# A change to a kernel

A Trainium2 kernel in raw Bass. Each change is traced through the code before it is run; then its result is given, and at the end why.

## The inputs

From the reference program:

~~~python
kernel_name = 'mk_metaformer_d2_conv_nchw128_r2_aad092'
~~~

The reference program's inputs, by name, type and shape:

~~~text
x: float32 [8, 64, 64, 64]
L0_conv_kernel_base: complex64 [513, 64, 64]
L0_ffn_router_w: float32 [64, 8]
L0_ffn_router_b: float32 [8]
L0_ffn_expert_w: float32 [8, 64, 64]
L0_ffn_expert_b: float32 [8, 64]
L1_conv_kernels: float32 [64, 1, 29, 29]
L1_ffn_router_w: float32 [64, 8]
L1_ffn_router_b: float32 [8]
L1_ffn_expert_w: float32 [8, 64, 64]
L1_ffn_expert_b: float32 [8, 64]
~~~

## The kernel

This version passes the check below. Parts that the changes do not touch are left out, as marked.

~~~python
from contextlib import ExitStack
import numpy as np
import concourse.bass as bass
from concourse import mybir
F32 = mybir.dt.float32
F16 = mybir.dt.float16
I32 = mybir.dt.int32
ALU = mybir.AluOpType
ACT = mybir.ActivationFunctionType
AX = mybir.AxisListType
B, C, H, W = 8, 64, 64, 64
P = 128
MODES = 32
NF = MODES // 2 + 1
NJ = 2 * NF
HI, WI = 8, 16
HB, WB = H // HI, W // WI
NT = HB * WB * B
BO, BP, B2 = 2, 2, 2
BH, BQ = 2, 4
KS = 29
NE = 8
KRING = 3
PITCH = 38
BY, BX = 6, 3
NBLOCK = BY * BX
TAPS = 2412
WINDOW = 1834
CENTRE = 31 * PITCH + 23
TAP_SCALE = 256.0
# ... lines 31 to 51 left out
        high = m.astype(np.float16)
# ... lines 53 to 55 left out
def metaformer(nc, x_chan, x_rows, x_tok, spec_pairs, spec_last, dft, dft16, inv_h, inv_c, ident, ident16,
               experts0, experts1, rank, taps, out):
    ctx = ExitStack()
    with ctx:
        def sb(name, cols, dt=F32):
            return ctx.enter_context(nc.sbuf_tensor(name, [P, cols], dt))
        def sem(name):
            return ctx.enter_context(nc.semaphore(name))
        pair = [ctx.enter_context(nc.psum_tensor(f"pair{i}", [P, 1024], F32)) for i in range(4)]
        bank = [pair[i // 2][:, 512 * (i % 2):512 * (i % 2) + 512] for i in range(8)]
        R1 = sb("R1", NT * C)
        X = sb("X", NT * C)
        R3 = sb("R3", 2 * 64 * P + 8 * P)
        XV = X[:, :].rearrange("p (t c) -> p t c", c=C)
# ... lines 70 to 95 left out
        ident_sb = sb("ident_sb", P)
        ident16_sb = sb("ident16_sb", P, F16)
        work = sb("work", 1480)
        stat = work[:, 0:384].rearrange("p (g k) -> p g k", k=6)
        piece_stat = [work[:, at:at + 384].rearrange("p (g k) -> p g k", k=6) for at in (0, 960)]
        small = [work[:, 384 + 64 * i:448 + 64 * i] for i in range(9)]
        tok_tmp = [work[:, 384 + 64 * i + 32:448 + 64 * i] for i in range(9)]
        wa = work[:, 960:1220].bitcast(F16)
# ... lines 104 to 110 stand in the diff
        prods = [r[:, at:at + 4 * 448].rearrange("p (t k) -> p t k", t=4)
                 for r, at in ((R3, 12288), (R3, 14336), (R1, 10240), (R3, 8192))]
        ident_scaled = inv_h_sb[:, 0:2 * P].bitcast(F32)
        quarter = [R1[:, 512 * i:512 * (i + 1)] for i in (24, 25, 26, 27, 0, 1, 2, 3)]
# ... lines 115 to 119 left out
        eps, minus_half_eps, three_halves, minus_half, eps_c, minus_half_eps_c, minus_half_c, scale_c = (
            rank_sb[:, NE + i:NE + i + 1] for i in range(8))
        taps_f32 = R1[:, 5120:5120 + TAPS]
        taps_16 = R1[:, 7680:7680 + TAPS // 2].bitcast(F16)
        taps_dram = nc.dram_tensor("taps_halves", [2, C, P, WINDOW], F16, kind="Internal")
        bands = [R3[:, WINDOW * i:WINDOW * (i + 1)].bitcast(F16).rearrange("p (s n) -> p s n", s=2)
# ... lines 126 to 138 stand in the diff
        dft_in = sem("dft_in")
# ... lines 140 to 178 left out
        stored = sem("stored")
        raw_in = sem("raw_in")
        weights_step = sem("weights_step")
        ones_ready = sem("ones_ready")
        ident_ready = sem("ident_ready")
        stats_ready = sem("stats_ready")
# ... lines 185 to 191 stand in the diff
        logits_ready = sem("logits_ready")
# ... lines 193 to 195 left out
        y_used = sem("y_used")
        half_ready = sem("half_ready")
        quarter_ready = sem("quarter_ready")
        sum_copied = sem("sum_copied")
        taps_in = sem("taps_in")
# ... lines 201 to 206 stand in the diff
        plane_low = sem("plane_low")
        bands_in = [sem(f"bands_in{i}") for i in range(4)]
        blocks_ready = sem("blocks_ready")
        low_blocks_ready = sem("low_blocks_ready")
        convolved = sem("convolved")
        conv_copied = sem("conv_copied")
        summed = sem("summed")
        CT = 32
        NCHUNK = NT // CT
        NPAIR = CT // 2
        EC = NE * C
# ... lines 218 to 233 stand in the diff
        PARTS_AT = (0, 1, 1, 3, 3, 4, 5, 7)
        SQUARE_AT, EXP_AT, ROOT_AT = 11, 12, 14
# ... lines 236 to 242 left out
        PIECE_STEPS = 10
        UNITS = ((0, 0, 32), (0, 32, 64), (1, 0, 32), (1, 32, 64), (2, 0, 64), (3, 0, 64))
        UNIT_AT = {0: 0, 4: 1, 8: 2, 12: 3, 16: 4, 24: 5}
# ... lines 246 to 251 stand in the diff
        NSTEP, PER_STEP = 8, 17
# ... lines 253 to 294 left out
        def _(sp):
# ... lines 296 to 343 left out
            sp.dma_start(raws_at[0], experts0).then_inc(raw_in, 16)
            sp.wait_ge(inv2, 32)
            for r in BLOCKS:
                sp.dma_start(taps_f32[r], taps).then_inc(taps_in, 16)
# ... lines 348 to 363 stand in the diff
                for i in range(4):
                    sp.wait_ge(blocks_ready, 4 * m + i + 1)
# ... lines 366 to 376 stand in the diff
            else:
                eng.wait_ge(inv2_read_v, g + 1 - sum(o < g for o in POOLED))
        @block.gpsimd
        def _(pool):
# ... lines 381 to 490 left out
            def add_again(layer, k, g):
# ... lines 492 to 494 left out
                if not (isinstance(k, int) and k == 0 and layer == 0):
# ... lines 496 to 501 stand in the diff
                    add_again(layer, k, g)
                    if ahead and g == CENTRE_AT:
                        centre_tokens(layer, k + 3, 1 - q)
                    if ahead and g == VAR_AT:
# ... lines 506 to 544 stand in the diff
                    token_newton(layer, k, k % 2)
# ... lines 546 to 548 left out
                for m in range(2):
                    expert_chunk(layer, 2 * m + 1, 1, True)
                    expert_chunk(layer, 2 * m + 2, 0, True)
                for k in range(5, NCHUNK):
# ... lines 553 to 560 stand in the diff
        @block.vector
        def _(dve):
            def root_step(i, sem, base, mean, rstd, tmp, stats, eps):
                s, dd, q, hv, t = tmp
                dve.wait_ge(sem, base + i)
                if i == 0:
                    dve.tensor_tensor(s, stats[:, :, 1], stats[:, :, 4], ALU.add)
# ... lines 568 to 574 stand in the diff
                    ins = dve.scalar_tensor_tensor(out=t, in0=dd, scalar=0.25, in1=q, op0=ALU.mult, op1=ALU.add)
# ... lines 576 to 611 left out
            def stats_part(layer, k, q, i):
                n = layer * NCHUNK + k
                if i == 0 and not (layer == 0 and isinstance(k, int) and k < 2):
                    dve.wait_ge(tok_step, (n - 2) * TOK_STEPS + 1)
                for t in range(4 * i, 4 * i + 4):
                    last = dve.bn_stats(stat[:, 32 * q + t, :], X[:, bass.ds(k * CT * C + t * C, C)])
                if i == 7:
                    last.then_inc(stats_ready, 1)
# ... lines 620 to 723 left out
            def low_parts(layer, k, j):
# ... lines 725 to 731 stand in the diff
                n = layer * NCHUNK + k
# ... lines 733 to 773 left out
            def weigh_pair(layer, k, q, p):
# ... lines 775 to 780 left out
                dve.tensor_tensor(pr.rearrange("p t (e c) -> p t e c", c=C),
                                  pair[p % 2][:, :].rearrange("p (t e c) -> p t e c", t=2, c=C)[:, :, 0:NE - 1, :],
                                  g.unsqueeze(3).to_broadcast([P, 2, NE - 1, C]), ALU.mult).then_inc(y_used, 1)
            def expert_chunk(layer, k, q, following, normed, ahead):
# ... lines 785 to 825 stand in the diff
                dve.tensor_tensor(low[:, at, :], plane[q].rearrange("p (c t) -> p c t", c=4), high[:, at, :],
                                  ALU.subtract).then_inc(plane_low, 1)
            def unpack(c, i, j):
                dve.wait_ge(bands_in[i], 16 * ((c - i) // 4 + 1) if isinstance(c, int) else 16 * c[1] + 16)
                n = c if isinstance(c, int) else c[0]
                if not isinstance(c, int) or c >= 2:
                    dve.wait_ge(convolved, n - 1)
                dve.tensor_copy(block_words(j, 0), band_words(i, 0)).then_inc(blocks_ready, 1)
            def add_channel(c, i):
                dve.wait_ge(convolved, c + 1)
# ... lines 836 to 850 stand in the diff
                plane_low_part(1, 1)
                with dve.Fori(1, GROUPS // 2) as m:
                    for h in range(2):
                        for i in range(4):
                            unpack((8 * m - 4 + 4 * h + i, 2 * m - 1 + h), i, i % 2)
                            add_channel(8 * m - 6 + 4 * h + i, (i + 2) % 4)
                            if i == 1:
                                plane_low_part(2 * m + h, h)
# ... lines 859 to 869 stand in the diff
                    dve.wait_ge(inv2, g + 1)
# ... lines 871 to 892 left out
            for layer in range(2):
                if layer:
                    for k in range(2):
# ... lines 896 to 913 stand in the diff
                    expert_chunk(layer, 2 * m + 2, 0, True, True, True)
# ... lines 915 to 920 left out
        def _(act):
# ... lines 922 to 1012 left out
            def square_gap(layer, k):
                base = (layer * NCHUNK + k) * TOK_STEPS
                act.wait_ge(tok_step, base + 1)
                act.activation(tok_tmp[3], tok_tmp[1], ACT.Square, scale=4.0).then_inc(tok_step, 1)
            def root_seed(layer, k):
                base = (layer * NCHUNK + k) * TOK_STEPS
                act.wait_ge(tok_step, base + 3)
                act.activation(tok_tmp[4], tok_tmp[3], ACT.Identity, bias=minus_half_eps, scale=-0.5 / C)
                act.activation(tok_tmp[5], tok_tmp[3], ACT.Ln, bias=eps, scale=1.0 / C).then_inc(tok_step, 1)
                act.wait_ge(tok_step, base + 4)
# ... lines 1023 to 1059 stand in the diff
            def exp_second(layer, k):
                n = layer * NCHUNK + k
                act.wait_ge(gate_step, n * GATE_STEPS + 7)
                act.activation(gs[6], gs[1], ACT.Exp, scale=1.0 / SCALE).then_inc(exped, 1)
                act.wait_ge(exped, 2 * n + 1)
                act.activation(gs[3], gs[6], ACT.Identity, bias=rank_sb[:, NE - 1:NE], scale=1.0).then_inc(exped, 1)
# ... lines 1066 to 1074 stand in the diff
                            if wanted and p == NORM_AT[j]:
# ... lines 1076 to 1084 left out
                    if following and p == EXP_AT:
# ... lines 1086 to 1091 stand in the diff
                if not isinstance(c, int) or c >= 2:
                    act.wait_ge(convolved, n - 1)
                act.copy(block_words(j, 1), band_words(i, 1)).then_inc(low_blocks_ready, 1)
            def plane_high_part(g, q):
# ... lines 1096 to 1101 stand in the diff
                    act.wait_ge(inv2, g + 1)
# ... lines 1103 to 1118 left out
            for layer in range(2):
                if layer:
# ... lines 1121 to 1158 stand in the diff
                    with act.Fori(1, GROUPS // 2) as m:
# ... lines 1160 to 1166 left out
        def _(pe):
# ... lines 1168 to 1264 left out
            for g in range(32):
# ... lines 1266 to 1274 left out
                mm.then_inc(inv1, 1)
            pe.wait_ge(inv1_low, 32)
# ... lines 1277 to 1285 stand in the diff
            def route(layer, k, q, j):
                n = layer * NCHUNK + k
                pe.wait_ge(parts_copied, n * 4 + j + 1)
                if j == 0 and not (layer == 0 and isinstance(k, int) and k == 0):
                    pe.wait_ge(gate_step, n * GATE_STEPS)
                for t in range(8 * j, 8 * j + 8):
                    dst = bank[6][:, t * NE:(t + 1) * NE]
                    pe.matmul(dst, u[q][:, t * P:(t + 1) * P], wa[:, EC:EC + NE], start=True, stop=False)
                    mm = pe.matmul(dst, vh[q][:, t * P:(t + 1) * P], wb[:, EC:EC + NE], start=False, stop=True)
                if j == 3:
                    mm.then_inc(logits_ready, 1)
            def expert_pair(layer, k, q, p):
                n = (layer * NCHUNK + k) * NPAIR + p
                if not (isinstance(k, int) and k == 0 and layer == 0 and p < 2):
                    pe.wait_ge(y_used, n - 1)
                for i in range(2):
                    t = 2 * p + i
                    dst = pair[p % 2][:, i * EC:i * EC + EW]
                    pe.matmul(dst, u[q][:, t * P:(t + 1) * P], wa[:, 0:EW], start=True, stop=False)
                    mm = pe.matmul(dst, vh[q][:, t * P:(t + 1) * P], wb[:, 0:EW], start=False, stop=True)
                mm.then_inc(y_ready, 1)
            def sum_octet(layer, k, q, o):
# ... lines 1308 to 1311 left out
                for i in range(2):
# ... lines 1313 to 1318 left out
                    for t in range(8 * o + 4 * i, 8 * o + 4 * i + 4):
                        dst = bank[7][:, C * (t - 8 * o):C * (t - 8 * o + 1)]
                        pe.matmul(dst, u[q][:, t * P:(t + 1) * P], wa[:, EW:EC], start=False, stop=False)
# ... lines 1322 to 1347 stand in the diff
                acc = bank[i][:, 0:NT].rearrange("p (y x b) -> p y x b", y=HB, x=WB)
# ... lines 1349 to 1375 left out
            for layer in range(2):
# ... lines 1377 to 1379 left out
                pe.wait_ge(ones_ready, 2 * (layer + 1))
                pe.wait_ge(ident_ready, 1)
                pe.wait_ge(weights_step, WEIGHT_STEPS * (layer + 1))
# ... lines 1383 to 1397 stand in the diff
                        channel(i, i, 0, False)
# ... lines 1399 to 1404 left out
    low = np.zeros((64, m.shape[1]), np.float32)
    low[0] = low[32] = b
# ... lines 1407 to 1417 left out
    last = kb[f ** 2 + (NF - 1) ** 2].transpose(2, 3, 0, 1)
# ... lines 1419 to 1443 left out
~~~

## The check

Each version is built for the chip and then run in the instruction-level simulator with its race detector on. The run must end, and the outputs must be finite and agree with the reference within bounds. A version can fail by a data race, a semaphore race, a deadlock, NaN or inf, wrong values, a read of memory that it has not written, or a refusal by the build. The simulator fills memory that was never written with NaN and refuses most reads of bytes that still belong to an earlier tile.

## Change 1, to the kernel above

~~~diff
--- before.py
+++ after.py
@@ -104,7 +104,7 @@
         wb = work[:, 1220:1480].bitcast(F16)
         u = [R3[:, 2048 * i:2048 * (i + 1)].bitcast(F16) for i in range(2)]
         vh = [R3[:, 4096 + 2048 * i:4096 + 2048 * (i + 1)].bitcast(F16) for i in range(2)]
-        xn = {j: R3[:, 8192 + 512 * j:8192 + 512 * (j + 1)] for j in (1, 3)}
+        xn = [R3[:, 8192 + 512 * j:8192 + 512 * (j + 1)] for j in range(4)]
         xn_psum = bank[5]
         parts = [R3[:, 10240 + 512 * i:10240 + 512 * (i + 1)].bitcast(F16) for i in range(4)]
         gate = [R3[:, 16384 + 256 * i:16640 + 256 * i] for i in range(2)]
@@ -126,13 +126,13 @@
                  for i in range(4)]
         o = 4 * WINDOW
         blocks = [R3[:, o + NBLOCK * P * i:o + NBLOCK * P * (i + 1)].bitcast(F16).rearrange(
-            "p (s y x m) -> p s y x m", s=2, y=BY, x=BX) for i in range(2)]
+            "p (s y x m) -> p s y x m", s=2, y=BY, x=BX) for i in (1, 0)]
         o += 2 * NBLOCK * P
         plane = [R3[:, o + 1024 * i:o + 1024 * (i + 1)] for i in range(2)]
         o += 2048
         stat_all = R1[:, 14336:14336 + NT * 6].rearrange("p (t k) -> p t k", k=6)
-        o += NT * 6
-        wide = [R3[:, o + NT * i:o + NT * (i + 1)] for i in range(7)]
+        plane_shift, plane_root = work[:, 0:NT], work[:, NT:2 * NT]
+        plane_tmp = [R1[:, 5120 + NT * i:5120 + NT * (i + 1)] for i in range(5)]
         high = R1[:, 0:NT * C // 2].bitcast(F16).rearrange("p (c t) -> p c t", c=C)
         low = R1[:, NT * C // 2:NT * C].bitcast(F16).rearrange("p (c t) -> p c t", c=C)
         const_in = sem("const_in")
@@ -185,7 +185,6 @@
         tok_step = sem("tok_step")
         tok_normed = sem("tok_normed")
         across = sem("across")
-        tok_normed_p = sem("tok_normed_p")
         tok_high = sem("tok_high")
         tok_low = sem("tok_low")
         parts_copied = sem("parts_copied")
@@ -201,6 +200,14 @@
         taps_step = sem("taps_step")
         taps_out = sem("taps_out")
         plane_step = sem("plane_step")
+        early_measured = sem("early_measured")
+        early_step = sem("early_step")
+        first_step = sem("first_step")
+        first_high = sem("first_high")
+        first_low = sem("first_low")
+        last_summed = sem("last_summed")
+        last_copied = sem("last_copied")
+        tok_normed_v = sem("tok_normed_v")
         plane_centred = sem("plane_centred")
         plane_normed = sem("plane_normed")
         plane_high = sem("plane_high")
@@ -218,16 +225,24 @@
         SCALE = 64.0
         WEIGHT_STEPS = 7
         EW = (NE - 1) * C
-        TAPS_STEPS = 3
+        TAPS_STEPS = 2
         ROOT_STEPS = 13
-        PLANE_STEPS = 1 + ROOT_STEPS
+        PLANE_STEPS = 2 * (1 + ROOT_STEPS)
+        EARLY, LATE = 120, 240
+        EARLY_STEPS = 10
         TOK_STEPS = 10
         GROUPS = C // 4
         GATE_STEPS = 15
         NQUAD = NPAIR // 2
         NOCT = NPAIR // 4
         NORM_AT, LOW_AT, TURN_AT, ROUTE_AT = (4, 8, 12, 0), (6, 10, 14, 2), (9, 13, 1, 5), (0, 1, 3, 7)
-        FIRST_ROUTE = (2, 3, 4, 7)
+        FIRST_ROUTE = (2, 5, 7, 9)
+        START_NORMS = {1: (1, 2), 3: (1, 3), 5: (2, 0), 8: (2, 1), 12: (2, 2)}
+        START_LOWS = {1: (1, 1), 3: (1, 2), 5: (1, 3), 7: (2, 0), 10: (2, 1), 14: (2, 2)}
+        START_TURNS = {0: (1, 0), 3: (1, 1), 5: (1, 2), 7: (1, 3), 9: (2, 0), 13: (2, 1)}
+        START_GATES = {9: (0, 1), 10: (2, 3), 11: (4, 5), 12: (6, 7), 13: (8, 9), 14: (10, 11), 15: (12, 13, 14)}
+        START_PARTS = (2, 3, 4, 4, 5, 6, 7, 8)
+        START_EXP = 13
         NORM_AHEAD, LOW_AHEAD, TURN_AHEAD = 3, 3, 2
         SUM_AT, COPY_AT, SUM_LAG = 0, 1, 2
         GATES_AT = {8: (0, 1), 9: (2, 3), 10: (4, 5), 11: (6, 7), 12: (8, 9), 13: (10, 11), 14: (12, 13, 14)}
@@ -246,6 +261,7 @@
         ROOT_FROM = {0: 1, 4: 2, 8: 3, 12: 4, 20: 5}
         FIRST_H = 27
         HALF_PAIRS = ((0, 0), (0, 1), (1, 0))
+        ONES = float(np.array([1.0, 1.0], np.float16).view(np.float32)[0])
         BLOCKS = (slice(0, 64), slice(64, 128))
         DOWN1, DOWN2 = 1.0 / 64, 1.0 / 64
         SYMMETRIC = [(a, b) for a in range(16) for b in range(a, 16)]
@@ -348,16 +364,18 @@
             sp.wait_ge(taps_step, TAPS_STEPS)
             for p in range(P):
                 at = (WI - 1 - p // HI) * PITCH + HI - 1 - p % HI
-                sp.wait_ge(y_used, 4 + 7 * p // 8)
+                sp.wait_ge(y_used, 12 + 2 * p // 3)
                 sp.dma_start(taps_dram[:, :, p, :].rearrange("s c n -> (s c) n"),
                              taps_16[:, at:at + WINDOW]).then_inc(taps_out, 16)
             sp.wait_ge(taps_out, P * 16)
-            sp.wait_ge(sum_copied, NOCT * NCHUNK)
             def load_bands(c, i):
                 src = bass.AP(taps_dram[:, :, :, :].tensor, c * P * WINDOW,
                               [[WINDOW, P], [C * P * WINDOW, 2], [1, WINDOW]])
                 sp.dma_start(bands[i], src).then_inc(bands_in[i], 16)
-            for i in range(4):
+            sp.wait_ge(summed, NOCT * (NCHUNK - 1))
+            load_bands(0, 0)
+            sp.wait_ge(summed, NOCT * NCHUNK)
+            for i in range(1, 4):
                 load_bands(i, i)
             sp.dma_start(raws_at[1], experts1).then_inc(raw_in, 16)
             with sp.Fori(0, C // 4 - 1) as m:
@@ -366,11 +384,19 @@
                     sp.wait_ge(low_blocks_ready, 4 * m + i + 1)
                     load_bands(4 * m + 4 + i, i)
             sp.wait_ge(conv_copied, C)
-            for i in range(2 * NCHUNK):
+            def store(tile, tiles):
+                at = slice(tile * C, (tile + tiles) * C)
+                sp.dma_start(out[:, at], X[:, at]).then_inc(stored, 16)
+            for i in range(2 * NCHUNK - 1):
                 sp.wait_ge(sum_copied, NOCT * NCHUNK + (i + 1) * NOCT // 2)
-                at = slice(i * CT * C // 2, (i + 1) * CT * C // 2)
-                sp.dma_start(out[:, at], X[:, at]).then_inc(stored, 16)
-            sp.wait_ge(stored, 2 * NCHUNK * 16)
+                store(i * CT // 2, CT // 2)
+            sp.wait_ge(sum_copied, 2 * NOCT * NCHUNK - 1)
+            store(NT - 16, 8)
+            sp.wait_ge(last_copied, 2)
+            store(NT - 8, 4)
+            sp.wait_ge(sum_copied, 2 * NOCT * NCHUNK)
+            store(NT - 4, 4)
+            sp.wait_ge(stored, (2 * NCHUNK + 2) * 16)
         def group_added(eng, g):
             if g in POOLED:
                 eng.wait_ge(inv2_read_p, POOLED.index(g) + 1)
@@ -496,6 +522,33 @@
                     pool.wait_ge(summed, (layer * NCHUNK + k - 1) * NOCT + g // 2 + 1)
                 w = quarter[g].rearrange("p (t k) -> p t k", t=4)
                 pool.tensor_tensor(w, pr[:, :, 192:320], pr[:, :, 320:448], ALU.add).then_inc(quarter_ready, 1)
+            def early_root(part):
+                at = slice(0, EARLY)
+                stats = stat_all[:, at, :]
+                shift, root = plane_shift[:, at], plane_root[:, at]
+                total, gap, spread, t, seed = (m[:, at] for m in plane_tmp)
+                if part == 0:
+                    pool.wait_ge(early_measured, 1)
+                    pool.wait_ge(taps_out, P * 16)
+                    pool.tensor_tensor(total, stats[:, :, 1], stats[:, :, 4], ALU.add)
+                    pool.tensor_tensor(gap, stats[:, :, 1], stats[:, :, 4], ALU.subtract)
+                    pool.tensor_tensor(spread, stats[:, :, 2], stats[:, :, 5], ALU.add).then_inc(early_step, 1)
+                elif part == 1:
+                    pool.wait_ge(early_step, 2)
+                    pool.tensor_tensor(spread, gap, spread, ALU.add).then_inc(early_step, 1)
+                elif part == 2:
+                    pool.wait_ge(early_step, 5)
+                    pool.tensor_tensor(shift, total, minus_half.to_broadcast([P, EARLY]), ALU.mult)
+                    pool.tensor_tensor(t, seed, seed, ALU.mult).then_inc(early_step, 1)
+                elif part == 3:
+                    pool.wait_ge(early_step, 6)
+                    pool.tensor_tensor(t, t, gap, ALU.mult).then_inc(early_step, 1)
+                elif part == 4:
+                    pool.wait_ge(early_step, 7)
+                    pool.tensor_tensor(t, t, three_halves.to_broadcast([P, EARLY]), ALU.add).then_inc(early_step, 1)
+                elif part == 5:
+                    pool.wait_ge(early_step, 8)
+                    pool.tensor_tensor(root, seed, t, ALU.mult).then_inc(early_step, 1)
             def expert_chunk(layer, k, q, ahead):
                 for g in range(NQUAD):
                     add_quad(layer, k, g)
@@ -506,39 +559,35 @@
                         token_variance(layer, k + 3, 1 - q)
                     if ahead and g == NEWTON_AT:
                         token_newton(layer, k + 3, 1 - q)
+                    if layer == 0 and k == NCHUNK - 2 and g >= 5:
+                        early_root(g - 5)
+                    if layer == 0 and k == NCHUNK - 1 and g < 3:
+                        early_root(g + 3)
             def normalise_plane(g, q):
                 if not isinstance(g, int) or g >= 2:
                     pool.wait_ge(plane_low, g - 1)
                 src = XV[:, :, bass.ds(4 * g, 4)].rearrange("p t c -> p c t")
                 dst = plane[q].rearrange("p (c t) -> p c t", c=4)
-                mean, root = (m.unsqueeze(1).to_broadcast([P, 4, NT]) for m in wide[0:2])
-                pool.tensor_tensor(dst, src, mean, ALU.subtract).then_inc(plane_centred, 1)
-                pool.wait_ge(plane_centred, g + 1)
+                shift, root = (m.unsqueeze(1).to_broadcast([P, 4, NT]) for m in (plane_shift, plane_root))
+                pool.tensor_tensor(dst, src, shift, ALU.add).then_inc(plane_centred, 1)
+                pool.wait_ge(plane_centred, g)
+                if isinstance(g, int):
+                    pool.wait_ge(plane_normed, 1)
                 pool.tensor_tensor(dst, dst, root, ALU.mult).then_inc(plane_normed, 1)
             for layer in range(2):
                 if layer:
-                    pool.wait_ge(convolved, C)
+                    pool.wait_ge(blocks_ready, C)
+                    pool.wait_ge(low_blocks_ready, C)
+                for q in range(2):
+                    if layer and q:
+                        pool.wait_ge(convolved, C)
+                    pool.memset(vh[q][64:128, :].bitcast(F32), ONES).then_inc(ones_ready, 1)
+                    pool.wait_ge(ones_ready, 2 * layer + q + 1)
+                if layer:
+                    pool.wait_ge(conv_copied, C)
                     centre_tokens(1, 0, 0)
                     token_variance(1, 0, 0)
                     token_newton(1, 0, 0)
-                    pool.wait_ge(tok_step, (NCHUNK + 1) * TOK_STEPS)
-                for q in range(2):
-                    if layer and q:
-                        pool.wait_ge(tok_normed_p, 2)
-                    pool.memset(vh[q][64:128, :], 1.0).then_inc(ones_ready, 1)
-                    pool.wait_ge(ones_ready, 2 * layer + q + 1)
-                    if layer:
-                        j = 2 * q + 1
-                        if q == 0:
-                            pool.wait_ge(tok_low, NCHUNK * 4)
-                        dst = xn[j].rearrange("p (t c) -> p t c", c=C)
-                        at = slice(8 * j, 8 * j + 8)
-                        root, shift = small[1][:, at], small[0][:, at]
-                        pool.tensor_tensor(dst, XV[:, at, :], root.unsqueeze(2).to_broadcast([P, 8, C]), ALU.mult
-                                           ).then_inc(tok_normed_p, 1)
-                        pool.wait_ge(tok_normed_p, 2 * q + 1)
-                        pool.tensor_tensor(dst, dst, shift.unsqueeze(2).to_broadcast([P, 8, C]), ALU.add
-                                           ).then_inc(tok_normed_p, 1)
                 for k in (1, 2):
                     centre_tokens(layer, k, k % 2)
                     token_variance(layer, k, k % 2)
@@ -553,8 +602,7 @@
                     expert_chunk(layer, k, k % 2, False)
                 if layer == 0:
                     pool.wait_ge(plane_step, PLANE_STEPS)
-                    for g in range(2):
-                        normalise_plane(g, g)
+                    normalise_plane(1, 1)
                     with pool.Fori(1, GROUPS // 2) as m:
                         normalise_plane(2 * m, 0)
                         normalise_plane(2 * m + 1, 1)
@@ -568,7 +616,7 @@
                     dve.tensor_tensor(dd, stats[:, :, 1], stats[:, :, 4], ALU.subtract)
                     ins = dve.tensor_tensor(q, stats[:, :, 2], stats[:, :, 5], ALU.add)
                 elif i == 1:
-                    dve.tensor_scalar(mean, s, 0.5, None, ALU.mult)
+                    dve.tensor_scalar(mean, s, -0.5, None, ALU.mult)
                     dve.tensor_scalar(q, q, 1.0 / C, eps, ALU.mult, ALU.add)
                     ins = dve.tensor_tensor(dd, dd, dd, ALU.mult)
                 elif i == 2:
@@ -725,7 +773,7 @@
                 n = (layer * NCHUNK + k) * 4 + j
                 dve.wait_ge(tok_high, n + 1)
                 pp = parts[j].rearrange("p (t s c) -> p t s c", s=2, c=C)
-                src = xn[j] if layer and isinstance(k, int) and k == 0 and j % 2 == 1 else xn_psum
+                src = xn[j] if layer and k == 0 else xn_psum
                 dve.tensor_tensor(pp[:, :, 1, :], src.rearrange("p (t c) -> p t c", c=C), pp[:, :, 0, :],
                                   ALU.subtract).then_inc(tok_low, 1)
             def gate_part(layer, k, q, i):
@@ -785,41 +833,67 @@
                 dve.wait_ge(gate_step, (layer * NCHUNK + k + 1) * GATE_STEPS)
                 for p in range(NPAIR):
                     weigh_pair(layer, k, q, p)
-                    if isinstance(k, int) and k == 0 and p == 0:
-                        low_parts(layer, 1, 2)
+                    if k == 0:
+                        if layer and p < 2:
+                            for i in range(4 + 2 * p, 6 + 2 * p):
+                                stats_part(layer, 2, 0, i)
+                        if p in START_LOWS:
+                            low_parts(layer, *START_LOWS[p])
+                        for i in range(8):
+                            if p == START_PARTS[i]:
+                                stats_part(layer, 3, 1, i)
+                        for i in START_GATES.get(p, ()):
+                            gate_part(layer, 1, 1, i)
+                        if not layer and p == 13:
+                            taps_low()
+                        continue
                     if following and p in LOW_AT[LOW_AHEAD:]:
                         low_parts(layer, k + 1, LOW_AT.index(p))
                     for i in range(8):
                         if ahead and p == PARTS_AT[i]:
                             stats_part(layer, k + 3, 1 - q, i)
-                    if not layer and isinstance(k, int) and k == NCHUNK - 2 and p < 8:
-                        plane_stats(8 * p, 8 * p + 8)
-                    if not layer and isinstance(k, int) and k == 0 and 7 <= p < 7 + TAPS_STEPS:
-                        taps_part(p - 7)
-                    if not layer and isinstance(k, int) and k == NCHUNK - 1:
-                        plane_stats(64 + 8 * p, 72 + 8 * p)
+                    if not layer and k == NCHUNK - 3 and p < 12:
+                        plane_stats(4 * p, 4 * p + 4)
+                    if not layer and k == NCHUNK - 2 and p < 8:
+                        plane_stats(48 + 9 * p, 57 + 9 * p)
+                    if not layer and k == NCHUNK - 1 and p < 15:
+                        plane_stats(EARLY + 8 * p, EARLY + 8 * p + 8)
                     if following and p in GATES_AT:
                         for i in GATES_AT[p]:
                             gate_part(layer, k + 1, 1 - q, i)
                     if normed and p in LOW_AT[:LOW_AHEAD]:
                         low_parts(layer, k + 2, LOW_AT.index(p))
-            def taps_part(i):
-                if i == 0:
-                    dve.wait_ge(taps_in, 32)
-                    ins = dve.tensor_scalar(taps_f32, taps_f32, TAP_SCALE, None, ALU.mult)
-                elif i == 1:
-                    dve.wait_ge(taps_step, 1)
-                    ins = dve.tensor_copy(taps_16, taps_f32)
+            def taps_low():
+                dve.wait_ge(taps_step, 1)
+                r = BLOCKS[1]
+                dve.scalar_tensor_tensor(out=taps_16[r], in0=taps_f32[r], scalar=TAP_SCALE, in1=taps_16[r],
+                                         op0=ALU.mult, op1=ALU.subtract).then_inc(taps_step, 1)
+            def plane_stats(lo, hi):
+                if hi == NT - 4:
+                    dve.wait_ge(last_copied, 1)
                 else:
-                    dve.wait_ge(taps_step, 2)
-                    ins = dve.tensor_tensor(taps_16[BLOCKS[1]], taps_f32[BLOCKS[1]], taps_16[BLOCKS[1]], ALU.subtract)
-                ins.then_inc(taps_step, 1)
-            def plane_stats(lo, hi):
-                dve.wait_ge(sum_copied, -(-hi // 8))
+                    dve.wait_ge(sum_copied, -(-hi // 8))
                 for t in range(lo, hi):
                     last = dve.bn_stats(stat_all[:, t, :], XV[:, t, :])
-                if hi == NT:
+                if hi == EARLY:
+                    last.then_inc(early_measured, 1)
+                if hi in (LATE, NT):
                     last.then_inc(plane_step, 1)
+            def first_plane(i, lo, hi):
+                src = XV[:, :, lo:hi].rearrange("p t c -> p c t")
+                dst = plane[0].rearrange("p (c t) -> p c t", c=4)[:, lo:hi, :]
+                m = plane_root if i else plane_shift
+                m = m.unsqueeze(1).to_broadcast([P, hi - lo, NT])
+                if i:
+                    dve.wait_ge(first_step, 1 if lo == 0 else 3)
+                    last = dve.tensor_tensor(dst, dst, m, ALU.mult)
+                else:
+                    last = dve.tensor_tensor(dst, src, m, ALU.add)
+                last.then_inc(plane_normed if lo and i else first_step, 1)
+            def first_plane_low(lo, hi):
+                dve.wait_ge(first_high if lo == 0 else plane_high, 1)
+                dve.tensor_tensor(low[:, lo:hi, :], plane[0].rearrange("p (c t) -> p c t", c=4)[:, lo:hi, :],
+                                  high[:, lo:hi, :], ALU.subtract).then_inc(plane_low if lo else first_low, 1)
             def plane_low_part(g, q):
                 dve.wait_ge(plane_high, g + 1)
                 at = bass.ds(4 * g, 4)
@@ -836,15 +910,29 @@
                 xt = XV[:, :, bass.ds(c, 1)].rearrange("p t c -> p (t c)")
                 dve.scalar_tensor_tensor(out=xt, in0=bank[i][:, 0:NT], scalar=1.0 / TAP_SCALE, in1=xt,
                                          op0=ALU.mult, op1=ALU.add).then_inc(conv_copied, 1)
+            def plane_roots(lo, hi, base):
+                at = slice(lo, hi)
+                for i in range(ROOT_STEPS):
+                    root_step(i, plane_step, base, plane_shift[:, at], plane_root[:, at], [m[:, at] for m in plane_tmp],
+                              stat_all[:, at, :], 1e-6)
             def convolution():
                 dve.wait_ge(taps_out, P * 16)
-                for lo in range(192, NT, 8):
-                    plane_stats(lo, lo + 8)
-                for i in range(ROOT_STEPS):
-                    root_step(i, plane_step, 1, wide[0], wide[1], wide[2:7], stat_all, 1e-6)
-                for i in range(2):
-                    unpack(i, i, i)
-                plane_low_part(0, 0)
+                plane_roots(EARLY, LATE, 1)
+                dve.wait_ge(quarter_ready, NQUAD * NCHUNK)
+                unpack(0, 0, 0)
+                plane_stats(LATE, NT - 8)
+                plane_stats(NT - 8, NT - 4)
+                plane_stats(NT - 4, NT)
+                plane_roots(LATE, NT, 2 + ROOT_STEPS)
+                dve.wait_ge(plane_step, PLANE_STEPS)
+                dve.wait_ge(early_step, 9)
+                first_plane(0, 0, 1)
+                first_plane(1, 0, 1)
+                first_plane(0, 1, 4)
+                first_plane_low(0, 1)
+                first_plane(1, 1, 4)
+                unpack(1, 1, 1)
+                first_plane_low(1, 4)
                 for i in range(2, 4):
                     unpack(i, i, i % 2)
                     add_channel(i - 2, i - 2)
@@ -859,11 +947,23 @@
                 for i in range(4):
                     unpack(C - 4 + i, i, i % 2)
                     add_channel(C - 6 + i, (i + 2) % 4)
+                    for n in range(2 * i, min(2 * i + 2, WEIGHT_STEPS)):
+                        weights_part(1, n)
                 for i in range(2, 4):
                     add_channel(C - 4 + i, i)
-                for i in range(WEIGHT_STEPS):
-                    weights_part(1, i)
                 dve.wait_ge(conv_copied, C)
+            def normalise_first(j, i):
+                at = slice(8 * j, 8 * j + 8)
+                dst = xn[j].rearrange("p (t c) -> p t c", c=C)
+                if i == 0:
+                    if j == 0:
+                        dve.wait_ge(tok_step, (NCHUNK + 1) * TOK_STEPS)
+                    last = dve.tensor_tensor(dst, XV[:, at, :], small[1][:, at].unsqueeze(2).to_broadcast([P, 8, C]),
+                                             ALU.mult)
+                else:
+                    dve.wait_ge(tok_normed_v, 2 * j + 1)
+                    last = dve.tensor_tensor(dst, dst, small[0][:, at].unsqueeze(2).to_broadcast([P, 8, C]), ALU.add)
+                last.then_inc(tok_normed_v, 1)
             dve.wait_ge(x_in, 64)
             for g in range(32):
                 if g not in POOLED:
@@ -896,18 +996,20 @@
                         for i in range(8):
                             stats_part(1, k, k, i)
                     for j in range(4):
-                        low_parts(1, 0, j)
-                        if j == 1:
-                            for i in range(8):
-                                stats_part(1, 2, 0, i)
+                        normalise_first(j, 0)
+                        normalise_first(j, 1)
+                        if j:
+                            low_parts(1, 0, j - 1)
+                    low_parts(1, 0, 3)
+                    for i in range(4):
+                        stats_part(1, 2, 0, i)
                 group_added(dve, 31)
                 group_added(dve, POOLED[-1])
                 dve.wait_ge(weights_step, (layer + 1) * WEIGHT_STEPS)
                 for i in range(GATE_STEPS):
                     gate_part(layer, 0, 0, i)
-                    if i == 7:
+                    if i == 8:
                         low_parts(layer, 1, 0)
-                low_parts(layer, 1, 1)
                 expert_chunk(layer, 0, 0, True, True, True)
                 for m in range(2):
                     expert_chunk(layer, 2 * m + 1, 1, True, True, True)
@@ -1023,37 +1125,36 @@
                 act.activation(tok_tmp[6], tok_tmp[5], ACT.Exp, scale=-0.5).then_inc(tok_step, 1)
             def normalise(layer, k, q, j, tiles=range(8)):
                 n = layer * NCHUNK + k
-                startup = layer and isinstance(k, int) and k == 0
-                by_pool = startup and j % 2 == 1
                 if 0 in tiles:
                     if j == 0:
                         act.wait_ge(tok_step, (n + 1) * TOK_STEPS)
-                    if by_pool:
-                        act.wait_ge(tok_normed_p, j + 1)
-                    elif layer or j or not (isinstance(k, int) and k == 0):
-                        act.wait_ge(tok_low, n * 4 + (j - 1 if startup and j else j))
-                for t in range(0) if by_pool else tiles:
+                    if layer or j or k:
+                        act.wait_ge(tok_low, n * 4 + j)
+                for t in tiles:
                     at = 8 * j + t
                     last = act.activation(xn_psum[:, t * C:(t + 1) * C], X[:, bass.ds(k * CT * C + at * C, C)],
                                           ACT.Identity, bias=small[2 * q][:, at:at + 1],
                                           scale=small[2 * q + 1][:, at:at + 1])
                 if 7 not in tiles:
                     return
-                if not by_pool:
-                    last.then_inc(tok_normed, 1)
-                if layer or not (isinstance(k, int) and k == 0):
+                last.then_inc(tok_normed, 1)
+                if layer or k:
                     act.wait_ge(across, n * 4 + j - 3)
-                if not by_pool:
-                    missing = 0 if not layer else j // 2 if startup else 2
-                    act.wait_ge(tok_normed, n * 4 + j + 1 - missing)
+                act.wait_ge(tok_normed, n * 4 + j + 1 - 4 * layer)
+                take_high(j, xn_psum)
+            def take_high(j, src):
                 act.copy(parts[j].rearrange("p (t s c) -> p t s c", s=2, c=C)[:, :, 0, :],
-                         (xn[j] if by_pool else xn_psum).rearrange("p (t c) -> p t c", c=C)).then_inc(tok_high, 1)
+                         src.rearrange("p (t c) -> p t c", c=C)).then_inc(tok_high, 1)
+            def high_first(j):
+                act.wait_ge(tok_normed_v, 2 * j + 2)
+                act.wait_ge(across, NCHUNK * 4 + j - 3)
+                take_high(j, xn[j])
             def copy_parts(layer, k, q, j):
                 n = (layer * NCHUNK + k) * 4 + j
                 act.wait_ge(across, n + 1)
                 if layer or not isinstance(k, int) or k >= 2:
                     act.wait_ge(summed, (layer * NCHUNK + k - 2) * NOCT + j + 1)
-                src = bank[4]
+                src = bank[4 + j % 2] if layer and k == 0 else bank[4]
                 at = slice(8 * j * P, 8 * (j + 1) * P)
                 act.copy(u[q][:, at].bitcast(F32), src)
                 act.copy(vh[q][0:64, at].bitcast(F32), src[0:64]).then_inc(parts_copied, 1)
@@ -1066,9 +1167,56 @@
             def copy_sum(layer, k, o):
                 act.wait_ge(summed, (layer * NCHUNK + k) * NOCT + o + 1)
                 act.mul(X[:, bass.ds((k * NOCT + o) * 512, 512)], bank[7], 1.0 / SCALE).then_inc(sum_copied, 1)
+            def copy_last(layer, i):
+                at = (NT - 8 + 4 * i) * C
+                if i == 0:
+                    act.wait_ge(last_summed, layer + 1)
+                    act.mul(X[:, at:at + 256], bank[7][:, 0:256], 1.0 / SCALE).then_inc(last_copied, 1)
+                else:
+                    act.wait_ge(summed, (layer + 1) * NCHUNK * NOCT)
+                    act.mul(X[:, at:at + 256], bank[5][:, 0:256], 1.0 / SCALE).then_inc(sum_copied, 1)
+            def early_seed(part):
+                gap, spread, t, seed = (m[:, 0:EARLY] for m in plane_tmp[1:5])
+                if part == 0:
+                    act.wait_ge(early_step, 1)
+                    act.activation(gap, gap, ACT.Square, scale=4.0).then_inc(early_step, 1)
+                else:
+                    act.wait_ge(early_step, 3)
+                    act.activation(gap, spread, ACT.Identity, bias=minus_half_eps_c, scale=-0.5 / C)
+                    act.activation(t, spread, ACT.Ln, bias=eps_c, scale=1.0 / C).then_inc(early_step, 1)
+                    act.wait_ge(early_step, 4)
+                    act.activation(seed, t, ACT.Exp, scale=-0.5).then_inc(early_step, 1)
+            def taps_high():
+                act.wait_ge(taps_in, 32)
+                act.mul(taps_16, taps_f32, TAP_SCALE).then_inc(taps_step, 1)
+            def start_chunk(layer):
+                for p in range(NPAIR):
+                    if p % 4 == COPY_AT and p >= 4 * SUM_LAG:
+                        copy_sum(layer, 0, p // 4 - SUM_LAG)
+                    if p in START_NORMS:
+                        k, j = START_NORMS[p]
+                        normalise(layer, k, k % 2, j, range(0, 4))
+                    if p - 1 in START_NORMS:
+                        k, j = START_NORMS[p - 1]
+                        normalise(layer, k, k % 2, j, range(4, 8))
+                    if p in START_TURNS:
+                        k, j = START_TURNS[p]
+                        copy_parts(layer, k, k % 2, j)
+                    if p == 1:
+                        square_gap(layer, 2)
+                    if p == 2:
+                        root_seed(layer, 2)
+                    if not layer and p == 10:
+                        taps_high()
+                    if p == SQUARE_AT:
+                        square_gap(layer, 3)
+                    if p == START_EXP:
+                        exp_second(layer, 1)
+                    if p == ROOT_AT:
+                        root_seed(layer, 3)
             def expert_chunk(layer, k, q, following, normed, ahead):
                 for p in range(NPAIR):
-                    if p % 4 == COPY_AT and not (isinstance(k, int) and k == 0 and p < 4 * SUM_LAG):
+                    if p % 4 == COPY_AT:
                         copy_sum(layer, k, p // 4 - SUM_LAG)
                     for ahead_by, wanted, js in ((1, following, (3,)), (2, normed, (0, 1, 2))):
                         for j in js:
@@ -1086,6 +1234,8 @@
                         exp_second(layer, k + 1)
                     if ahead and p == ROOT_AT:
                         root_seed(layer, k + 3)
+                    if layer == 0 and k == NCHUNK - 2 and p in (13, 15):
+                        early_seed(p // 15)
             def unpack_low(c, i, j):
                 act.wait_ge(bands_in[i], 16 * ((c - i) // 4 + 1) if isinstance(c, int) else 16 * c[1] + 16)
                 n = c if isinstance(c, int) else c[0]
@@ -1096,6 +1246,13 @@
                 act.wait_ge(plane_normed, g + 1)
                 act.copy(high[:, bass.ds(4 * g, 4), :], plane[q].rearrange("p (c t) -> p c t", c=4)
                          ).then_inc(plane_high, 1)
+            def first_plane_high(lo, hi):
+                if lo == 0:
+                    act.wait_ge(first_step, 2)
+                else:
+                    act.wait_ge(plane_normed, 1)
+                act.copy(high[:, lo:hi, :], plane[0].rearrange("p (c t) -> p c t", c=4)[:, lo:hi, :]
+                         ).then_inc(plane_high if lo else first_high, 1)
             for g in range(32):
                 if g in POOLED:
                     n = POOLED.index(g)
@@ -1121,38 +1278,36 @@
                     act.wait_ge(conv_copied, C)
                     square_gap(1, 0)
                     root_seed(1, 0)
-                    normalise(1, 0, 0, 0)
-                    normalise(1, 0, 0, 1)
+                    high_first(0)
+                    high_first(1)
                     copy_parts(1, 0, 0, 0)
-                    normalise(1, 0, 0, 2)
+                    high_first(2)
                     copy_parts(1, 0, 0, 1)
-                    normalise(1, 0, 0, 3)
+                    square_gap(1, 1)
+                    high_first(3)
                     copy_parts(1, 0, 0, 2)
-                    square_gap(1, 1)
+                    root_seed(1, 1)
                     copy_parts(1, 0, 0, 3)
-                    root_seed(1, 1)
+                    act.wait_ge(parts_copied, NCHUNK * 4 + 4)
                     normalise(1, 1, 1, 0)
-                square_gap(layer, 2)
                 exp_second(layer, 0)
-                root_seed(layer, 2)
                 normalise(layer, 1, 1, 1)
-                copy_parts(layer, 1, 1, 0)
-                normalise(layer, 1, 1, 2)
-                copy_parts(layer, 1, 1, 1)
-                expert_chunk(layer, 0, 0, True, True, True)
+                start_chunk(layer)
                 for m in range(2):
                     expert_chunk(layer, 2 * m + 1, 1, True, True, True)
                     expert_chunk(layer, 2 * m + 2, 0, True, True, True)
                 expert_chunk(layer, 5, 1, True, True, False)
                 expert_chunk(layer, 6, 0, True, False, False)
                 expert_chunk(layer, 7, 1, False, False, False)
-                for o in range(NOCT - SUM_LAG, NOCT):
-                    copy_sum(layer, NCHUNK - 1, o)
+                copy_sum(layer, NCHUNK - 1, NOCT - 2)
+                copy_last(layer, 0)
+                copy_last(layer, 1)
                 if layer == 0:
-                    act.wait_ge(taps_out, P * 16)
-                    plane_high_part(0, 0)
+                    act.wait_ge(quarter_ready, NQUAD * NCHUNK)
                     unpack_low(0, 0, 0)
+                    first_plane_high(0, 1)
                     unpack_low(1, 1, 1)
+                    first_plane_high(1, 4)
                     plane_high_part(1, 1)
                     unpack_low(2, 2, 0)
                     unpack_low(3, 3, 1)
@@ -1277,9 +1432,10 @@
             def turn_tokens(layer, k, q, j):
                 n = (layer * NCHUNK + k) * 4 + j
                 pe.wait_ge(tok_low, n + 1)
-                if not (isinstance(k, int) and k == 0 and layer == 0 and j == 0):
-                    pe.wait_ge(parts_copied, n)
-                out_ = bank[4].bitcast(F16)
+                start = layer and k == 0
+                if n:
+                    pe.wait_ge(parts_copied, n - 1 if start else n)
+                out_ = bank[4 + j % 2 if start else 4].bitcast(F16)
                 for t in range(8):
                     mm = pe.transpose(out_[:, t * P:(t + 1) * P], parts[j][:, t * P:(t + 1) * P], ident16_sb[:, :])
                 mm.then_inc(across, 1)
@@ -1322,26 +1478,50 @@
                         mm = pe.matmul(dst, vh[q][:, t * P:(t + 1) * P], wb[:, EW:EC], start=False,
                                        stop=(t % 4 == 3))
                 mm.then_inc(summed, 1)
+            def sum_last(layer):
+                n = (layer + 1) * NCHUNK * NOCT - 1
+                pe.wait_ge(sum_copied, n)
+                for i in range(2):
+                    dst = bank[7 - 2 * i]
+                    w = quarter[(2 * NOCT - 2 + i) % 8].rearrange("p (t j c) -> p t j c", t=4, c=C)
+                    pe.matmul(dst[:, 0:256], ident_scaled, X[:, (NT - 8 + 4 * i) * C:(NT - 4 + 4 * i) * C],
+                              start=True, stop=False)
+                    for t in range(4):
+                        at = (CT - 8 + 4 * i + t) * P
+                        pe.matmul(dst[:, C * t:C * (t + 1)], u[1][:, at:at + P], wa[:, EW:EC], start=False, stop=False)
+                        pe.matmul(dst[:, C * t:C * (t + 1)], vh[1][:, at:at + P], wb[:, EW:EC], start=False, stop=False)
+                    pe.wait_ge(quarter_ready, 2 * n + 1 + i)
+                    for j in range(2):
+                        mm = pe.matmul(dst[:, 0:256], ident_sb[:, :], w[:, :, j, :], start=False, stop=(j == 1))
+                    mm.then_inc(summed if i else last_summed, 1)
+            def start_chunk(layer):
+                for p in range(NPAIR):
+                    if p % 4 == SUM_AT and p >= 4 * SUM_LAG:
+                        sum_octet(layer, 0, 0, p // 4 - SUM_LAG)
+                    expert_pair(layer, 0, 0, p)
+                    if p in START_TURNS:
+                        k, j = START_TURNS[p]
+                        turn_tokens(layer, k, k % 2, j)
+                    if p in FIRST_ROUTE:
+                        route(layer, 1, 1, FIRST_ROUTE.index(p))
             def expert_chunk(layer, k, q, following, normed):
                 for p in range(NPAIR):
-                    if p % 4 == SUM_AT and not (isinstance(k, int) and k == 0 and p < 4 * SUM_LAG):
+                    if p % 4 == SUM_AT:
                         o = p // 4 - SUM_LAG
                         sum_octet(layer, k if o >= 0 else k - 1, q if o >= 0 else 1 - q, o % NOCT)
                     expert_pair(layer, k, q, p)
-                    first = isinstance(k, int) and k == 0
-                    if first and p < TURN_AHEAD:
-                        turn_tokens(layer, 1, 1, p)
                     if following and p in TURN_AT[TURN_AHEAD:]:
                         turn_tokens(layer, k + 1, 1 - q, TURN_AT.index(p))
                     if normed and p in TURN_AT[:TURN_AHEAD]:
                         turn_tokens(layer, k + 2, q, TURN_AT.index(p))
-                    routes = FIRST_ROUTE if first else ROUTE_AT
-                    if following and p in routes:
-                        route(layer, k + 1, 1 - q, routes.index(p))
+                    if following and p in ROUTE_AT:
+                        route(layer, k + 1, 1 - q, ROUTE_AT.index(p))
             offsets = [(0, 0)] + [(y, x) for x in (-1, 0, 1) for y in range(-2, 3) if (y, x) != (0, 0)]
             def channel(c, i, group, later):
                 pe.wait_ge(blocks_ready, c + 1)
-                if i == 0:
+                if not later and i == 0:
+                    pe.wait_ge(first_low, 1)
+                elif i == 0 or (not later and i == 1):
                     pe.wait_ge(plane_low, group + 1)
                 if later:
                     pe.wait_ge(conv_copied, c - 3)
@@ -1383,15 +1563,15 @@
                 for j in range(4):
                     route(layer, 0, 0, j)
                 group_added(pe, 31)
-                expert_chunk(layer, 0, 0, True, True)
+                start_chunk(layer)
                 for m in range(2):
                     expert_chunk(layer, 2 * m + 1, 1, True, True)
                     expert_chunk(layer, 2 * m + 2, 0, True, True)
                 expert_chunk(layer, 5, 1, True, True)
                 expert_chunk(layer, 6, 0, True, False)
                 expert_chunk(layer, 7, 1, False, False)
-                for o in range(NOCT - SUM_LAG, NOCT):
-                    sum_octet(layer, NCHUNK - 1, 1, o)
+                sum_octet(layer, NCHUNK - 1, 1, NOCT - 2)
+                sum_last(layer)
                 if layer == 0:
                     pe.wait_ge(y_used, NCHUNK * NPAIR)
                     for i in range(4):
~~~

### Trace

1. The hunks in order.
- `xn` becomes four slots at R3 8192..10240. `blocks` order swaps to (1, 0). `wide` goes; `plane_shift`/`plane_root` move to work 0..1024 (NT = 8·4·8 = 256, so 0..512), and `plane_tmp` to R1 5120..6400.
- Semaphores: `tok_normed_p` goes; `early_*`, `first_*`, `last_*` and `tok_normed_v` arrive. TAPS_STEPS becomes 2 and PLANE_STEPS 28.
- SP: the tap stores wait on other `y_used` values, `load_bands(0, 0)` goes early, and the last output is stored in pieces.
- Pool: `early_root`, `normalise_plane` from g=1, and memsets as F32 `ONES`.
- DVE: mean factor -0.5, new start chunk, split `plane_stats`, `first_plane`, `normalise_first`.
- ACT: `take_high`, `copy_last`, `early_seed`, `taps_high`, `start_chunk`.
- PE: alternating banks in `turn_tokens`, `sum_last`, `start_chunk`, changed waits in `channel`.

2. Sizes. NT = 256 and CT = 32, so NCHUNK = 8, NPAIR = 16, NQUAD = 8, NOCT = 4. The plane statistics cover 0..120, 120..240 and 240..256. In chunk 5 the tiles are 0..48; in chunk 6, 48..120 (p=7: 111..120); in chunk 7, p<15, 120..240. `convolution` then does 240..248, 248..252 and 252..256. Every tile is covered once.

3. `plane_step`. `hi == LATE` increments to 1. `plane_roots(EARLY, LATE, 1)` starts at base 1 with 13 steps, giving 14. `hi == NT` gives 15, and the second root has base 2+13 = 15, ending at 28 = PLANE_STEPS. DVE does `root_step` whole. ROOT_STEPS is 13 in the passing code on DVE alone, so no ACT count is attached. Closed.

4. `early_step`. Pool part 0 → 1. ACT `early_seed(0)` waits 1 → 2. Pool part 1 waits 2 → 3. ACT part 1 waits 3 → 4 and then 5. Pool part 2 waits 5 → 6, part 3 → 7, part 4 → 8, part 5 → 9. DVE waits for 9. The formula: gap = -0.5/C·spread + minus_half_eps_c, t = Ln(spread/C + eps_c), seed = exp(-t/2), root = seed(1.5 + seed²·gap). That is the Newton step.
- The variance: part 0 makes gap = m1-m2 and spread = v1+v2. The ACT square with scale 4.0 gives 16·gap². For bn_stats of 32+32 elements, the total is v1+v2+16(m1-m2)², which matches `square_gap`. Do eps and eps_c differ? DVE's plane root passes 1e-6 while the token root uses `eps`; names ending `_c` are plausibly the 1e-6 ones. `minus_half_c` is left-out usage.

5. Does the order of `early_root` deadlock? Pool calls parts 0..2 in chunk 6 at g = 5, 6, 7. Part 0 needs `early_measured`, from DVE chunk 6 p=7, which needs `sum_copied` ≥ 15. Sum 15 (octets 0..14) means chunk 3 tiles up to 120, long done. It also needs `taps_out` = 2048. SP's last store waits for `y_used` ≥ 12 + 2·127//3 = 96. Chunk 6 starts at pair 96, so `y_used` 96 is met before it. No pool dependence stands in the way.
- ACT `early_seed(0)` is at chunk 6 p=13. ACT then waits for Pool g=5, which follows `y_used` for pairs 10, 11. DVE and PE are not blocked by that ACT wait: `copy_sum` for p=13 is past. Part 1 (p=15) needs early_step 3 from Pool g=6, requiring pairs 12, 13. PE pair 14 needs only y_used. PE's octets: `sum_octet` at p=12 is octet 1, waiting on quarters up to g=3. DVE pr reuse runs over four prods, so DVE pair 2g+8 waits on Pool g; Pool g=7 part 2 waits for ACT p=15, whose earlier items wait on PE, DVE and Pool's earlier parts. No cycle is visible.

6. Do the memory aliases of `plane_tmp` hold? R1 5120..6400 overlaps `taps_f32` (5120..7532), while `taps_16` is 7680..8886. The f32 taps are read by `taps_high` and `taps_low` before `taps_step` 2; taps_out follows from that. Pool waits for taps_out and DVE waits for it in `convolution`. `prods` at R1 10240..12032 and `quarter` at R1 12288..14336 and 0..2048 stay clear. `stat_all` is R1 14336..15872, and `low` is R1 8192..16384.
- `low` channel c occupies 128 words at 8192+128c. Channels 48 to 59 fall on `stat_all`, written long after the roots. `low[0:4]` covers 8192..8704, over `taps_16` (ends 8886); taps_out is waited on. `high` channel c covers 128c, so 0..512 for group 0 overlaps `quarter[4]`.

7. Does the write of `high[0:1]` race with PE reading `quarter`? `quarter[4..7]` = R1 0..2048. Quads go with g = 0..7. The last octet's quarters are (6, 7) via (2·4-2+i)%8, which is R1 1024..2048. Octet 2 uses quarters 4, 5. `high[:, 0:1]` covers words 0..128 in quarter 4. ACT has done `copy_last(1)`, which waited `summed` = 32, so PE's reads are complete. `high` up to channel 16 comes later. Closed by `act.wait_ge(summed, (layer + 1) * NCHUNK * NOCT)`.

8. Work region. `plane_shift` and `plane_root` are work 0..512, over `stat` (0..384) and small 384..512: small[0], small[1]. The early part writes columns 0..120 of each: work 0..120 and 256..376. Those are `stat` tiles; `stat` is two halves of 192, q=0 0..192 and q=1 192..384. Last token stats: chunk 7 (q=1), `stats_part` in chunk 4; Pool's centre for 7 read them in chunk 4. Part 2 in chunk 6 writes 0..120 after that, on Pool, which has since waited on `tok_step`. DVE's `plane_roots(EARLY, LATE)` writes shift 120..240 and root 376..496, crossing small[0] (384..448) and small[1] (448..512).
- Who still reads small[0], small[1]? They serve q=0: chunk 6, whose normalise runs in chunks 4 and 5 on ACT. DVE at `convolution` waits `taps_out` only, but has passed chunk 7's y_ready, downstream of tokens for chunk 7. tok_tmp[i] takes the second halves, also 416..448 and 448+32..; the last Newton was k=7. All upstream of logits. Closed by dependence.

9. Layer 1 use of work 0..512. `stats_part(1, 0, 0, i)` writes `stat` on DVE while Pool's `normalise_plane` reads shift. It runs after `convolution`, whose final `conv_copied` = 64 follows every plane. Closed.

10. `normalise_plane` counts. `plane_centred` now starts at g=1: the first increments to 1 and waits g=1. For g=2 it waits 2. `plane_normed`: DVE's `first_plane(1, 1, 4)` gives 1, as `lo and i` is true. Pool g=1 waits for plane_normed 1 before its increment, giving 2; ACT waits g+1 = 2. `isinstance(g, int)` is true only for the call with 1. Pool g≥2 waits `plane_low` g-1. `plane_low`: `first_plane_low(1, 4)` gives 1 and group 1 gives 2. For g=2 in slot 0 the wait is plane_low ≥ 1, met. Good.
- `first_step`: shift(0,1) → 1, shift... the order is i=0 (0,1) → 1; i=1 (0,1) waits 1 → 2; i=0 (1,4) → 3; i=1 (1,4) waits 3. ACT `first_plane_high(0, 1)` waits 2. `first_high` 1, and `first_plane_low(0, 1)` waits it. DVE issues low(0,1) before mult(1,4), and ACT high(1,4) waits plane_normed. ACT reaches it after `unpack_low(1, 1, 1)`, which needs bands_in[1]; SP loads it after summed 32. Fine.

11. Band 0 loads early: `sp.wait_ge(summed, NOCT * (NCHUNK - 1))` = 28, then R3 0..1834 is written. R3 0..2048 is u[0], used by chunk 6. PE's `sum_octet` for chunk 6's last octet is the 28th `summed`, completing u[0] reads. u[0] has no later writer in layer 0. Bands 1..3 lie in 1834..7336, over u[1] and vh, and wait for 32. Blocks are at R3 7336..; 18·128 = 2304 each, so blocks[1] of the list is 7336..9640 and blocks[0] is 9640..11944.
- `unpack(0, 0, 0)` and `unpack_low(0, 0, 0)` write 9640..11944, over `parts` and not vh. The reason for the swap is evident: block 0 avoids vh[1] (still read by `sum_last`). Does 9640..11944 touch `prods` at R3 8192 (8192..9984)? Yes, 9640..9984; DVE waits `quarter_ready` = 64 so Pool has finished prods reads, and ACT waits the same. Closed. `unpack(1, 1, 1)` and `unpack_low(1, 1, 1)` write 7336..9640, over the end of vh[1]; bands_in[1] follows summed 32. Closed.

12. Planes: o = 7336+4608 = 11944..13992, over prods[0] 12288..14080. DVE's writes to plane[0] (11944..12968) follow quarter_ready. Plane[1] by Pool is on its own prods plus DVE; Pool waits plane_step 28, later than DVE's products. Parts 10240..12288 are finished upstream.

13. `sum_last`. It uses bank 7 and bank 5; `sum_copied` 31 frees bank 7. Bank 5 is `xn_psum`, last read by DVE low long ago. `start=True` over 256 columns and later columns accumulate. Both groups sit in different banks. ACT `copy_last(0)` reads bank 7 after `last_summed`; PE is then in bank 5. `sum_copied`: `copy_sum(…, NOCT-2)` gives 31, `copy_last(1)` 32. In layer 1, does bank 7 or 5 collide? `plane_stats(NT - 8, NT - 4)` waits `last_copied` 1; `hi == NT` waits `sum_copied` 32. Convolution PE waits y_used, then `channel` i=0 writes bank[0]; channels use banks 0..3. Fine.

14. SP stores: 15 + 1 + 1 + 1 = 18 = 2·8+2. The store at 240..248 waits `sum_copied` 63, the next `last_copied` 2, then 64. Correct.

15. Start ordering in chunk 0. DVE lows: (1,0) before, then p=1 (1,1), 3 (1,2), 5 (1,3), 7 (2,0), 10, 14. ACT norms: (1,1) before start, (1,2) at p=1, (1,3) at 3, (2,0) at 5, 8, 12. Low (1,2) at DVE p=3 needs norm second half at ACT p=2. ACT at p=0 does `copy_parts` (1,0), waiting PE p=0's turn. ACT p=1 norm (1,2) waits low (1,1). ACT `root_seed(layer, 2)` at p=2 needs Pool's variance of 2, which needs stats 2; in layer 1, parts 4..7 come at DVE p=0, 1. But Pool's centre(1, 2) precedes its quads: DVE gets to p=1 without Pool, as prods has four slots. Pool's centre (1, 1) precedes. Fine. `stats_part(layer, 3, 1, 7)` at p=8 waits tok_step (n-2)·10+1, Pool's own centre 1.
- Gates: DVE p=9 needs logits of chunk 1, PE route j=3 at p=9, after expert_pair 9 and turn (2,0). Route 3 needs parts_copied (1,3), ACT p=7. Gate parts at DVE p=9 follow weigh_pair 9. PE turn (2,0) at p=9 waits low (2,0), DVE p=7. `exp_second` at ACT 13 needs gate_step 7, DVE p=12. ACT p=12 copy_sum octet 1 needs PE p=12's sum_octet, needing pairs up to 7's quarters. No cycle. PE pair 13 turn (2,1) needs low at DVE p=10. Good.

16. Layer 1 banks 4 and 5. `turn_tokens(1, 0, 0, j)` alternates: n-1 waits free the bank of j-2; for j=0, n=32, waiting 31 though 32 were done. j=1 into bank 5: reader of bank 5 is `copy_last` before. The ACT `parts_copied` ≥ 36 wait before `normalise(1, 1, 1, 0)` writes bank 5. `tok_normed` = 32+... layer 1 chunk 1 n=9: 36+j+1-4 = 33+j; 32 from layer 0 plus one. Correct. `turn_tokens(1, 1, 1, 0)` waits 36.
- `high_first(j)` waits across 32+j-3; parts[j] previous reader is the turn of chunk 7, long past.

17. `xn` at 8192..10240 in layer 1, with DVE writing after conv_copied 64: it overlaps blocks and PE's reads are complete by `convolved`. `quarter`/prods begin only later on the same DVE; xn[j] readers: ACT copies and DVE lows. prods[3] at R3 8192..9984 is written at pair 3, after tok_high, through low_parts. Closed. `raws_at[1]` and `weights_part(1, n)` inside the last convolution loop: wa is work 960.., wb 1220..; the raw location is left out. The moved parts write work and, in place, the raws; the passing code ran them just after the last `add_channel`. `weights_part` 0..6 is called in order.

18. The memset: vh[q][64:128].bitcast(F32) in layer 1. q=0 waits blocks_ready 64 and low_blocks_ready 64. vh[0] is 4096..6144: bands 2 (3668..5502) and 3 (5502..7336). Unpack reads are done. vh[1] 6144..8192 touches blocks[1]; q=1 waits `convolved` 64. ONES is the pair of fp16 1.0, 0x3C003C00, a finite float near 0.0078, kept exactly. Raws in vh space remain unseen.

19. `taps_low`: fused TAP_SCALE·taps − high for partitions 64..127; taps_f32 loaded in both blocks. In-place output equals in1 elementwise. ACT writes `taps_16` over R1 7680..8886 at p=10; the previous occupant is `v`, left out. `taps_step` 1, then 2; SP waits 2. SP's first y_used wait is 12, consistent.

20. Sign change of mean: `tensor_scalar(mean, s, -0.5)` with `first_plane` and Pool adding. Does another caller of `root_step` rely on a positive mean? Its only printed caller is `plane_roots`; tokens use `token_newton`. Early shift uses `minus_half`, used as -0.5. Consistent.

21. Weighing. No fault was found in the printed lines. The riskiest access is `unpack(0, 0, 0)` over old product slots, closed by `dve.wait_ge(quarter_ready, NQUAD * NCHUNK)`. The remaining risk lies in omitted lines: raw staging and the constants. The forecast is a pass.

Verdict before the run: it passes the check (chance of passing: 77 in 100).

### Result

The version passed the check. It also gave the right result on a Trainium2 chip.

## Why change 1 passed

A near version failed with a data race:

~~~text
RaceCondition: Single-core race (core 0)
WRITE(R3) without proper synchronization with prior op READ(R3) which is PE instruction #7070, but this WRITE is only synchronized with PE instructions through #7024.
Prior Instruction I-11774 :  PE Matmult out=[dt.float32@pair1_set+512:[[1024, 128], [1, 256]]] in=[dt.float16@R1_set:R[PE_tmp_11772][[32768, 128], [1, 256]], dt.float16@R3_set+15568:[[34816, 128], [1, 128]]] start_tensor_calc=True stop_tensor_calc=False tile_size=(128, 128) tile_position=(0, 0) 
Current Instruction I-1242 :  PL Memset wait:S[ones_ready]>=3 out=[dt.float32@R3_set+1120256:[[17408, 64], [1, 2048]]] mode=Const constant=1006648320  update:S[ones_ready]++1
~~~

From that version to this one:

~~~diff
--- before.py
+++ after.py
@@ -580,4 +580,6 @@
                     pool.wait_ge(low_blocks_ready, C)
                 for q in range(2):
+                    if layer and q:
+                        pool.wait_ge(convolved, C)
                     pool.memset(vh[q][64:128, :].bitcast(F32), ONES).then_inc(ones_ready, 1)
                     pool.wait_ge(ones_ready, 2 * layer + q + 1)
@@ -1287,4 +1289,5 @@
                     root_seed(1, 1)
                     copy_parts(1, 0, 0, 3)
+                    act.wait_ge(parts_copied, NCHUNK * 4 + 4)
                     normalise(1, 1, 1, 0)
                 exp_second(layer, 0)
~~~

The easiest place to break is the layer-1 memset of `vh[1][64:128]`, R3 words 6144..8192. It overlaps the block at 7336..9640, which under `for i in (1, 0)` is `blocks[1]`. `blocks_ready` and `low_blocks_ready` at C show that unpacking finished, not that PE has read the last blocks. PE then still reads the block. `pool.wait_ge(convolved, C)` orders the memset after those reads.

The near version lacked that line. The repair also adds an ACT wait on `parts_copied`, which puts `copy_parts(1, 0, 0, 3)`'s read of bank 5 before `normalise(1, 1, 1, 0)` writes that bank; the message does not concern it. The near version's write at R3_set+1120256 is 64·17408 + 6144: partition 64, word 6144. The constant 1006648320 is `ONES` (0x3C003C00), and `ones_ready`>=3 places it at layer 1, q=1. PE's Matmult read fp16 element 15568, word 7784, inside `blocks[1]`. Its output pair1+512 is bank 3. Pool was ordered through PE #7024, while the read is #7070.

For q=0, words 4096..6144 cover only band storage, which DVE and ACT read when unpacking, so the two block waits suffice.

The rule is from the code and message: a wait that proves a buffer filled does not prove it read. The Trainium skill's overview calls unsynchronized access between engines a real hazard. The message shows no chip run of the near version; this version gave the right result on the chip.

The trace in hindsight. Step 18 decided it: it found the `blocks[1]` overlap and the `convolved` wait. Step 21 nevertheless ranked `unpack(0, 0, 0)` riskiest.

Step 1, "work 0..1024": the two planes take 0..512, as its own bracket says. Step 15, "ACT p=12 copy_sum octet 1": COPY_AT is 1, so it falls at p=13. Step 15 also puts the `tok_step` wait on `stats_part(layer, 3, 1, 7)` at p=8: the wait stands under `if i == 0`, so it belongs to part 0, at p=2. Step 17 has `quarter` begin on DVE, but Pool writes it, in R1. Step 17, "written at pair 3": a product slot holds four tiles, two pairs, so slot 3 likely starts at pair 6, as step 5's own formula implies.

Steps 3 (`root_step` body), 4 (`eps_c`), 17 and 18 (raw staging) rested on left-out lines or a guess. The pass settles those doubts for the simulator, and the chip result was also right.

To carry over. When a memset is moved earlier over memory that another engine's matmuls read, compute the overlap in words and check that its wait counts the reader's completion, not the copy that filled the buffer.
